# A change to a kernel

A Trainium2 kernel in raw Bass. Each change is traced through the code before it is run; then its result is given, and at the end why.

## The inputs

From the reference program:

~~~python
kernel_name = 'mk_gps_d1_gnn_r8_a1f707'
~~~

The reference program's inputs, by name, type and shape:

~~~text
x: float32 [1250, 512]
src: int32 [40000]
dst: int32 [40000]
edge_attr_20: float32 [40000, 20]
edge_attr_3: float32 [40000, 3]
edge_weight: float32 [40000]
L0_gnn_W_in2f_s: float32 [128, 128]
L0_gnn_W_in2f_v: float32 [128, 128]
L0_gnn_Wf1: float32 [20, 128]
L0_gnn_bf1: float32 [128]
L0_gnn_Wf2: float32 [128, 768]
L0_gnn_bf2: float32 [768]
L0_gnn_W1_s: float32 [256, 128]
L0_gnn_W1_v: float32 [256, 128]
L0_gnn_W2_s: float32 [128, 128]
L0_gnn_W2_v: float32 [128, 128]
L0_mix_Wq: float32 [512, 512]
L0_mix_bq: float32 [512]
L0_mix_Wk: float32 [512, 512]
L0_mix_bk: float32 [512]
L0_mix_Wv: float32 [512, 512]
L0_mix_bv: float32 [512]
L0_mix_Wo: float32 [512, 512]
L0_mix_bo: float32 [512]
L0_mix_gamma: float32 [512]
L0_mix_beta: float32 [512]
L0_ffn_router_w: float32 [8, 512]
L0_ffn_w_gate: float32 [8, 512, 1024]
L0_ffn_w_up: float32 [8, 512, 1024]
L0_ffn_w_down: float32 [8, 1024, 512]
~~~

## The kernel

This version passes the check below. Parts that the changes do not touch are left out, as marked.

~~~python
from contextlib import ExitStack
import concourse.bass as bass
from concourse import mybir
import numpy as np
F32 = mybir.dt.float32
BF16 = mybir.dt.bfloat16
I32 = mybir.dt.int32
U32 = mybir.dt.uint32
ALU = mybir.AluOpType
ACT = mybir.ActivationFunctionType
AX = mybir.AxisListType
P = 128
N, D = 1250, 512
NC_, CR = 10, 125
DJ = D // P
E = 40000
EP, EC = 125, 320
assert EP * EC == E
EF = E // P
# ... lines 20 to 28 left out
NG = -(-N // P)
TS = P // W
NB = NG * TS
assert N <= W * NB
DIV_S = 16
DIV_M = -(-2 ** DIV_S // NB)
assert N * DIV_M < 2 ** 24 and all((n * DIV_M) >> DIV_S == n // NB for n in range(N))
# ... lines 36 to 41 left out
SCOLS = -(-SMAX // P)
# ... lines 43 to 49 left out
GR = 16
GT = P // GR
ZG = -(-(NB + 1) * GT // P)
ZR = NB * GR // P
ZI = ZG + ZR
H = 8
# ... lines 56 to 62 stand in the diff
EPS = 1e-5
COLS = [(0, 500), (500, 500), (1000, 250)]
BIG = 3.0e38
C_ID, C_TRI, C_IOTA = 0, P, 2 * P
C_REV = C_IOTA + NB
C_ONE = C_REV + EX
# ... lines 69 to 79 left out
NCONST = C_DUMP + NBLK + 1
def constants():
# ... lines 82 to 85 left out
    c[:, C_REV:C_REV + EX] = EX - np.arange(EX)
# ... lines 87 to 89 left out
    c[:, C_DUMP:] = N + np.arange(P * (NBLK + 1)).reshape(P, NBLK + 1) % P
# ... lines 91 to 107 left out
class Chain:
    def __init__(self, eng, sem):
        self.eng, self.sem, self.n = eng, sem, 0
    def __call__(self, ins):
        self.n += 1
        ins.then_inc(self.sem, 1)
        self.eng.wait_ge(self.sem, self.n)
def gps_layer(nc, t, out):
    ctx = ExitStack()
    with ctx:
        def sb(name, shape, dt=F32):
            return ctx.enter_context(nc.sbuf_tensor(name, shape, dt))
        def sem(name):
            return ctx.enter_context(nc.semaphore(name))
        table = nc.dram_tensor("node_table", (N, D), F32, kind="Internal").ap()
        edge_list = nc.dram_tensor("edge_list", ((NT + ZG * GR + ZR) * P, RECW), F32, kind="Internal").ap()
        z_rows = nc.dram_tensor("z_rows", (N + P, D), F32, kind="Internal").ap()
        slot_list = nc.dram_tensor("slot_list", ((NBLK + 1) * BLK, 2), F32, kind="Internal").ap()
        acc = nc.dram_tensor("out_sums", (N + P, D), F32, kind="Internal").ap()
        psum = ctx.enter_context(nc.psum_tensor("psum", [P, 8 * 512], F32))
        bank = [psum[:, i * 512:(i + 1) * 512] for i in range(8)]
        const = sb("const", [P, NKEEP])
        ident = const[:, C_ID:C_ID + P]
        xrow = sb("xrow", [P, NC_, D])
        stats = sb("stats", [P, NC_, 6])
        mv = sb("mv", [P, NC_, 2])
        rstd = sb("rstd", [P, NC_])
        small = sb("small", [P, 4])
        st_group = sb("st_group", [1, SCOLS * P], I32)
        scratch = sb("scratch", [P, TS * SCOLS * P])
        st_tile = scratch[0:1, :].bitcast(I32).rearrange("p (j s) -> p j s", j=TS)
        passes = sb("passes", [1, 1], I32)
        perm = sb("perm", [1, NB], I32)
        pair = sb("pair", [P, 2, NC_, 2])
# ... lines 142 to 148 stand in the diff
        w1 = sb("w1", [P, 4, P])
        w2 = sb("w2", [P, 2, P])
        routw = sb("routw", [P, DJ, EX])
        passed, front_over = sem("passed"), sem("front_over")
        BY_ACT = 3
        at_a, at_v = {}, {}
        def wait_alone(eng, s, value):
            eng.wait_ge(s, value)
            eng.sem_inc(passed, 1)
# ... lines 158 to 165 left out
        with ExitStack() as inner:
            def sbi(name, shape, dt=F32):
                return inner.enter_context(nc.sbuf_tensor(name, shape, dt))
            to_i = sbi("to_i", [P, EK], I32)
            sconst = sbi("sconst", [P, NCONST - NKEEP])
            at_i = sbi("at_i", [P, EK], I32)
            at_f = sbi("at_f", [P, EK])
            bk = sbi("bk", [P, EK], BF16)
            from_i = sbi("from_i", [P, EK], I32)
# ... lines 175 to 180 left out
            place = sbi("place", [P, EK], I32)
            tri_b, sel_b, col_b = sbi("tri_b", [P, P], BF16), sbi("sel_b", [P, NB], BF16), sbi("col_b", [P, P + NB - 1], BF16)
            cnt_i, nt, off, end = sbi("edges_i", [P, 1], I32), sbi("nt", [P, 1]), sbi("off", [P, 1]), sbi("end", [P, 1])
# ... lines 184 to 186 left out
            tail_i, rest_i, zero_at = sbi("tail_i", [P, ZI], I32), sbi("rest_i", [P, ZI], I32), sbi("zero_at", [P, ZI], I32)
# ... lines 188 to 191 left out
            ns, ends, first = sbi("ns", [P, NG]), sbi("ends", [P, NG]), sbi("first", [P, NG])
# ... lines 193 to 198 left out
            dump = sbi("dump", [P, NBLK + 1, 2])
# ... lines 200 to 207 left out
            ks = sbi("ks", [P, 2, D])
            xT = sbi("xT", [P, DJ, N])
            xn = sbi("xn", [P, NC_, D])
            wq, wk, wv, wo = (sbi(n, [P, DJ, D]) for n in ("wq", "wk", "wv", "wo"))
            rows = sbi("rows", [P, 5, D])
# ... lines 213 to 216 left out
            qT = spare[:, 0:DJ * N].rearrange("p (m n) -> p m n", m=DJ)
            ke = spare[:, DJ * N:DJ * N + 2 * D].rearrange("p (a d) -> p a d", a=2)
            kt_ = sbi("kt_", [P, 2, D])
# ... lines 220 to 237 left out
            var_ready, root_done, mean_s, pe_s = (sem(n_) for n_ in ("var_ready", "norm_root", "norm_done", "turned"))
# ... lines 239 to 271 left out
            def offsets(eng, g):
                if g == 0:
                    eng.wait_ge(tabs_done, 1)
                return {(g, j): eng.value_load(perm[0:1, g * TS + j:g * TS + j + 1], min_val=0, max_val=NB - 1) for j in range(TS)}
            assert PROJ_END <= NQ
            if True:
                @block.sync
                def _(sp):
                    flat = lambda n: t[n].rearrange("p t -> (p t)")
                    main = lambda n: flat(n)[0:P * EF].rearrange("(p t) -> p t", t=EF)
                    last = lambda n: flat(n)[P * EF:E].rearrange("(p t) -> p t", t=1)
# ... lines 283 to 285 left out
                    sp.dma_start(to_i[:ELAST, EF:EK], last("src")).then_inc(load_s, 16)
# ... lines 287 to 301 left out
                    sp.dma_start(from_i[:ELAST, EF:EK], last("dst")).then_inc(load_e, 16)
# ... lines 303 to 307 left out
                    for u in range(NQ):
# ... lines 309 to 313 left out
                        if u == KEYS_IN:
# ... lines 315 to 317 left out
                            for i, n in enumerate(("bk", "bv", "bo", "gamma", "beta")):
                                sp.dma_start(rows[:, i, :], t[n].to_broadcast([P, D])).then_inc(load_m, 16)
                        if u == ZEROS_OUT:
                            sp.wait_ge(quad_mm, u)
                            sp.dma_start(z_rows[N:N + P, :], zeros[:, 0:D]).then_inc(zeros_out, 16)
                            sp.dma_start(acc[N:N + P, :], zeros[:, 0:D]).then_inc(zeros_out, 16)
                            sp.wait_ge(dump_made, 1)
                            sp.dma_start(slot_list.rearrange("(p b) o -> p (b o)", p=P), dump[:].rearrange("p b o -> p (b o)")).then_inc(zeros_out, 16)
                        if u == QUERIES_IN:
# ... lines 327 to 330 left out
                            sp.dma_start(bias[:], t["bf2"].to_broadcast([P, D])).then_inc(load_w, 16)
# ... lines 332 to 375 left out
                def _(pe):
# ... lines 377 to 438 left out
                    def kv_sums(c):
                        pe.wait_ge(v_rows, c + 1)
                        pe.wait_ge(ks_rows, c + 1)
                        for g in range(DJ):
                            ins = nc.tensor.matmul(bank[4 + g // 2][:, (g % 2) * 256:(g % 2) * 256 + P + 1], ks[:CR, c % 2, g * P:(g + 1) * P],
                                                   vs[:CR, c % 2, g, 0:P + 1], start=(c == 0 and g % 2 == 0), stop=(c == NC_ - 1),
                                                   skip_group_check=True)
# ... lines 446 to 541 left out
                def _(act):
# ... lines 543 to 547 left out
                    def copy_edges(g):
# ... lines 549 to 555 left out
                        nc.scalar.copy(fT[:, g % 2, 0:n_, :], TQ[:, 0:n_ * P].rearrange("p (i e) -> p i e", e=P)).then_inc(f_done, 1)
# ... lines 557 to 574 left out
                    def copy_table(c):
# ... lines 576 to 578 left out
                        nc.scalar.mul(tab[:CR, c % 2, :], bank[2][:CR, :], float(P) ** -0.5).then_inc(table_copied, 1)
# ... lines 580 to 597 left out
                    def copy_o(c):
# ... lines 599 to 603 left out
                        nc.scalar.copy(aoT[:, c % 2, :, :], bank[2][:, 0:DJ * CR].rearrange("p (j n) -> p j n", j=DJ)).then_inc(o_turned, 1)
# ... lines 605 to 613 left out
                    nc.scalar.copy(sel_b[:], sconst[:, C_SEL - NKEEP:C_SEL - NKEEP + NB]).then_inc(cast_s, 1)
# ... lines 615 to 642 left out
                def _(dve):
# ... lines 644 to 653 left out
                    def weights_b(g):
# ... lines 655 to 661 left out
                        nc.vector.tensor_tensor(cc[:, g % 2, 0:n_, 1:4], r[:, :, RY:RY + 3], rc[:, 0:n_].unsqueeze(2).to_broadcast([P, n_, 3]),
                                                ALU.mult).then_inc(cc_done, 1)
                    def equal(u):
# ... lines 665 to 668 left out
                        nc.vector.tensor_tensor(eq[:, u % 2, 0:n_], iota.to_broadcast([P, n_, W]),
                                                at_f[:, u * QC:u * QC + n_].unsqueeze(2).to_broadcast([P, n_, W]), ALU.is_equal).then_inc(eq_done, 1)
                    def record(u):
# ... lines 672 to 679 left out
                        nc.vector.tensor_tensor(r[:, :, RO:RDST].rearrange("p j (v w) -> p j v w", v=4),
                                                eq[:, u % 2, 0:n_].unsqueeze(2).to_broadcast([P, n_, 4, W]),
                                                cc[:, u // FG % 2, u % FG * QC:u % FG * QC + n_, :].unsqueeze(3).to_broadcast([P, n_, 4, W]), ALU.mult).then_inc(hot_done, 1)
# ... lines 683 to 692 left out
                    def ranks():
                        h_ = P // 2
# ... lines 695 to 704 left out
                    def tables():
# ... lines 706 to 734 left out
                        nc.vector.tensor_tensor(tb[:, 0:TS, :].rearrange("p j s -> p s j"), t_lo[:], t_hi[:], ALU.mult).then_inc(tabs_s, 1)
# ... lines 736 to 813 left out
                    for b in range(NB):
                        nc.vector.tensor_scalar(member[:, b, :], bk[:], float(b), None, ALU.is_equal).then_inc(member_s, 1)
# ... lines 816 to 823 left out
                    nc.vector.tensor_copy(nt[:], cnt_i[:]).then_inc(counted, 1)
# ... lines 825 to 855 left out
                    nc.vector.tensor_copy(dump[:, :, 0].bitcast(I32), sconst[:, C_DUMP - NKEEP:C_DUMP - NKEEP + NBLK + 1]).then_inc(dump_made, 1)
                    dve.wait_ge(load_e, 16 * 2)
                    for u in range(NQ + 1):
# ... lines 859 to 884 left out
                        if u in NORM_AT:
                            dve.wait_ge(root_done, 1)
                            for c in NORM_AT[u]:
                                nc.vector.tensor_scalar(xn[:CR, c, :], xrow[:CR, c, :], mv[:CR, c, 0:1], rstd[:CR, c:c + 1],
                                                        ALU.subtract, ALU.mult).then_inc(mean_s, 1)
# ... lines 890 to 893 left out
                        if u == TABS_AT:
# ... lines 895 to 897 left out
                            nc.vector.tensor_scalar(st_group[:], TAB[TS][0:1, 0:SCOLS * P], float(NG - 1), None, ALU.min).then_inc(tabs_done, 1)
# ... lines 899 to 920 left out
                    dve.sem_inc(front_over, 1)
        w_ctx = ctx.enter_context(ExitStack())
        halves = [w_ctx.enter_context(nc.sbuf_tensor(n_, [P, max(3 * DJ * HID, NG * 8 * P)], F32)) for n_ in ("shared0", "shared")]
        shared0, shared = halves
        wgate, wup, wdown = ([h_[:, i_ * DJ * HID:(i_ + 1) * DJ * HID].rearrange("p (j h) -> p j h", j=nj) for h_ in halves]
                             for i_, nj in enumerate((DJ, DJ, HM)))
        w_in_s = [sem(f"expert_loaded{u}") for u in range(2)]
# ... lines 928 to 930 left out
        with ExitStack() as agg_ctx:
            agg = shared[:, 0:NG * 8 * P].rearrange("p (g c) -> p g c", g=NG)
            with ExitStack() as edge_ctx:
# ... lines 934 to 950 left out
                if True:
                    @block.sync
                    def _(sp):
# ... lines 954 to 962 left out
                        def fetch(u, tiles):
                            for j in range(TS):
                                sp.dma_start(er[:, u, j, :], edge_list[bass.ds(tiles[j] * P, P), :]).then_inc(rec_in[u], 16)
# ... lines 966 to 976 left out
                    def _(pool):
                        n = n_passes(pool)
                        def gather(k):
                            ix = er[:, k // TS, k % TS, RDST:RDST + 1].bitcast(U32)
                            nc.gpsimd.indirect_dma_start(out=gat[:, k % G, :], out_offset=None, in_=table,
                                                         in_offset=bass.IndirectOffsetOnAxis(ap=ix, axis=0)).then_inc(gathered[k % G], 16)
# ... lines 983 to 994 left out
                    def _(act):
                        n = n_passes(act)
                        def copy_hidden(u, st):
                            act.wait_ge(turned_h, st + 1)
                            act.wait_ge(w_mm, st * TS + TS)
                            nc.scalar.copy(hT[:, u % 2, :], TP[u % 2][:]).then_inc(h_done, 1)
                        def seed(k, q):
                            if not (isinstance(q, int) and q < TS):
                                act.wait_ge(made, q * 2 - 2 * (TS - 1))
                            nc.scalar.copy(WP[k % TS][:], bias[:]).then_inc(seeded, 1)
                        def store_sums(st):
# ... lines 1006 to 1008 left out
                            nc.scalar.copy(agg[:, bass.ds(b, 1), :].rearrange("p b c -> p (b c)"), SUMS).then_inc(sums_read, 1)
                        act.sem_inc(sums_read, 1)
# ... lines 1011 to 1026 left out
                    def _(dve):
                        n = n_passes(dve)
                        def messages(k, q, st, landed):
# ... lines 1030 to 1033 left out
                            nc.vector.tensor_tensor(m[:, 0:8:7, :], g[:, 0:P].unsqueeze(1).to_broadcast([P, 2, P]),
                                                    w[:, 0:2 * P].rearrange("p (a f) -> p a f", a=2), ALU.mult).then_inc(made, 1)
                            nc.vector.tensor_tensor(m[:, 1:7, :].rearrange("p (a i) f -> p a i f", a=2),
                                                    g[:, P:D].rearrange("p (i f) -> p i f", i=3).unsqueeze(1).to_broadcast([P, 2, 3, P]),
                                                    w[:, 2 * P:4 * P].rearrange("p (a f) -> p a f", a=2).unsqueeze(2).to_broadcast([P, 2, 3, P]),
                                                    ALU.mult).then_inc(made, 1)
# ... lines 1040 to 1048 left out
                    def _(pe):
                        n = n_passes(pe)
                        def turn_hidden(u, st, landed):
                            pe.wait_ge(rec_in[u], landed)
                            for j in range(TS):
                                ins = nc.tensor.transpose(TP[u % 2][:, j * P:(j + 1) * P], er[:, u, j, 0:P], ident)
                            ins.then_inc(turned_h, 1)
                        def filters(k):
                            nc.tensor.matmul(WP[k % TS][:], hT[:, (k // TS) % 2, (k % TS) * P:(k % TS + 1) * P], wf2[:],
                                             start=False, stop=True, skip_group_check=True).then_inc(w_mm, 1)
                        def sums(u, st):
                            pe.wait_ge(made, st * (2 * TS) + 2 * TS)
                            pe.wait_ge(sums_read, st + 1)
                            for j in range(TS):
                                nc.tensor.matmul(SUMS[j * W:(j + 1) * W, 0:4 * P], er[:, u, j, RO:RO + W],
                                                 msg[:, (u % 2) * TS + j, 0:4, :].rearrange("p c f -> p (c f)"),
                                                 start=False, stop=True, skip_group_check=True)
                            for v in range(1, 4):
                                for j in range(TS):
                                    ins = nc.tensor.matmul(SUMS[j * W:(j + 1) * W, 4 * P:8 * P].rearrange("w (c f) -> w c f", f=P)[:, 0:v + 1:v, :],
                                                           er[:, u, j, RO + v * W:RO + (v + 1) * W],
                                                           msg[:, (u % 2) * TS + j, 3 + v:8:4 - v, :],
                                                           start=False, stop=(v == 3), skip_group_check=True)
                            ins.then_inc(summed, 1)
                        pe.sem_inc(w_mm, 2 * TS)
                        pe.sem_inc(summed, 2)
                        pe.wait_ge(front_over, 1)
                        for k in range(TS):
                            nc.tensor.matmul(WP[k][:], ident, wf2[:], start=True, stop=True)
                        pe.wait_ge(msg_clear, 1)
                        for k in range(2):
                            ins = nc.tensor.matmul(SUMS[:, k * 4 * P:(k + 1) * 4 * P], ident, msg[:, 0, 0:4, :].rearrange("p c f -> p (c f)"),
                                                   start=True, stop=True)
                        ins.then_inc(opened, 1)
                        for st in range(2):
                            turn_hidden(st, st, 16 * TS)
# ... lines 1085 to 1088 left out
                        with pe.Fori(0, n) as it:
                            for u in range(NU):
# ... lines 1091 to 1097 left out
                                turn_hidden((u + 2) % NU, st + 2, it * (16 * TS) + 16 * TS * (1 + (u + 2) // NU))
# ... lines 1099 to 1103 left out
            with nc.Block() as block:
                def place_sums(copy, at, i, g, half_, done):
                    src = bank[i % 4 * 2 + half_][:].rearrange("p (c j w) -> p c w j", c=4, j=TS)
                    for j in range(TS):
                        ins = copy(aggT[:].rearrange("p c (w b) -> p c w b", b=NB)[:, half_ * 4:half_ * 4 + 4, :, bass.ds(at[g, j], 1)], src[:, :, :, j:j + 1])
                    ins.then_inc(done, 1)
                @block.sync
                def _(sp):
# ... lines 1112 to 1116 left out
                    for w, view, nj in w_views:
                        sp.dma_start(w[0], view[:, 0:nj, :]).then_inc(w_in_s[0], 16)
                @block.vector
                def _(dve):
                    a, b = float(2 * P) ** -0.5, float(P) ** -0.5
                    def part(g):
                        nc.vector.tensor_tensor(agg[:, g, :], agg[:, g, :], agg[:, g - 1, :], ALU.subtract).then_inc(parted, 1)
# ... lines 1124 to 1131 left out
                    nc.vector.tensor_scalar(w1[:, 0, :], w1[:, 0, :], Y0 * a, None, ALU.mult)
                    nc.vector.tensor_scalar(w1[:, 1, :], w1[:, 1, :], a / float(np.sqrt(3.0)), None, ALU.mult)
                    nc.vector.tensor_scalar(w1[:, 2, :], w1[:, 2, :], a, None, ALU.mult)
                    nc.vector.tensor_scalar(w1[:, 3, :], w1[:, 3, :], Y0 * a, None, ALU.mult)
                    nc.vector.tensor_scalar(w2[:], w2[:], b, None, ALU.mult).then_inc(w_scaled, 1)
                @block.tensor
                def _(pe):
                    for i, g in enumerate(reversed(range(NG))):
# ... lines 1140 to 1143 left out
                        for c in range(8):
                            ins = nc.tensor.transpose(psum[:, (i % 4) * 1024 + c * P:(i % 4) * 1024 + (c + 1) * P], agg[:, g, c * P:(c + 1) * P], ident)
                        ins.then_inc(agg_turned, 1)
                @block.scalar
                def _(act):
                    for i, g in enumerate(reversed(range(NG))):
                        act.wait_ge(agg_turned, i + 1)
                        place_sums(nc.scalar.copy, at_a, i, g, 0, placed_a)
                        if g < BY_ACT:
                            place_sums(nc.scalar.copy, at_a, i, g, 1, placed_c)
            with ExitStack() as node_ctx:
                def sbn(name, shape, dt=F32):
                    return node_ctx.enter_context(nc.sbuf_tensor(name, shape, dt))
                sT = sbn("sT", [P, N])
                vT = sbn("vT", [P, 3, N])
                z = sbn("z", [P, ZB, D])
# ... lines 1160 to 1174 stand in the diff
                    "node_mm", "node_copied", "node_soft", "node_s_done", "node_s_steps"))
                g_mm, x2_done, z_done, z_turn, z_turned, l_mm = (sem(n_) for n_ in ("gnn_mm", "x2_done", "z_done", "z_turn", "z_turned", "logits_mm"))
                z_out, nchain, d_done, e_done, m_done, p_mm2 = (sem(n_) for n_ in (
                    "z_out", "node_chain", "gap_done", "gap_exp", "choices", "prefix_mm"))
                z_out = [z_out] + [sem(f"z_out{i}") for i in range(1, ZB)]
# ... lines 1180 to 1184 left out
                with nc.Block() as block:
                    @block.sync
                    def _(sp):
                        sp.dma_start(tok[:CR, :], t["token_cols"]).then_inc(tok_in, 16)
                        for w, view, nj in w_views:
                            sp.dma_start(w[1], view[:, nj:2 * nj, :]).then_inc(w_in_s[1], 16)
# ... lines 1191 to 1199 left out
                    def _(pe):
# ... lines 1201 to 1221 left out
                        def turn(c):
                            pe.wait_ge(z_done, c + 1)
                            if c >= 2:
                                pe.wait_ge(z_turned, c - 1)
                            for j in range(DJ):
                                ins = nc.tensor.transpose(bank[4 + c % 2][:, j * CR:(j + 1) * CR], z[:CR, c % ZB, j * P:(j + 1) * P],
                                                          const[:CR, C_ID:C_ID + CR])
                            ins.then_inc(z_turn, 1)
                        def logits(c):
                            pe.wait_ge(z_turned, c + 1)
                            for j in range(DJ):
                                ins = nc.tensor.matmul(bank[6][:CR, c * EX:(c + 1) * EX], zc[:, c % 2 * DJ + j, :], routw[:, j, :],
# ... lines 1234 to 1239 left out
                        for c in range(NC_ + 2):
                            if c + 2 < NC_:
                                second_layer(c + 2)
                            if 1 <= c <= NC_:
                                turn(c - 1)
# ... lines 1245 to 1249 left out
                        by_e = mtot[:CR].rearrange("p c e -> p e c")
                        nc.tensor.matmul(bank[5][:, 0:NC_ * EX], const[:CR, C_ONE:C_ONE + P], by_e, start=True, stop=True).then_inc(p_mm2, 1)
                        nc.tensor.matmul(bank[7][:CR, 0:NC_ * EX], const[:CR, C_TRI:C_TRI + CR], by_e, start=True, stop=True).then_inc(p_mm2, 1)
                    @block.scalar
                    def _(act):
                        nc.scalar.preload_act_table_set("natural_log_exp_and_others")
                        def layer(k):
                            n0, nn = COLS[k]
                            for o in range(OUTS):
# ... lines 1259 to 1261 left out
                                if o:
                                    nc.scalar.copy(vT[:, o - 1, n0:n0 + nn], ps).then_inc(n_copied, 1)
# ... lines 1264 to 1273 left out
                        def copy_turned(c):
                            act.wait_ge(z_turn, c + 1)
                            if c >= 2:
                                act.wait_ge(l_mm, c - 1)
                            nc.scalar.copy(zc[:, c % 2 * DJ:(c % 2 + 1) * DJ, :], bank[4 + c % 2][:, 0:DJ * CR].rearrange("p (j n) -> p j n", j=DJ)).then_inc(z_turned, 1)
# ... lines 1279 to 1286 left out
                        for c in range(NC_):
                            if c + 1 < NC_:
                                root(c + 1)
                            if c >= 1:
                                copy_turned(c - 1)
                            if c == AT:
                                layer(2)
                        copy_turned(NC_ - 1)
                        act.wait_ge(d_done, 1)
                        nc.scalar.activation(dd[:CR, :], dd[:CR, :], ACT.Exp).then_inc(e_done, 1)
                    @block.vector
                    def _(dve):
                        link = Chain(dve, nchain)
# ... lines 1300 to 1305 stand in the diff
                        nc.vector.tensor_copy(tok_b[:CR], tok_2[:CR])
                        for k in range(2):
                            nc.vector.tensor_copy(pair[:CR, k, :, 0].bitcast(I32), tok[:CR, :])
                        def soft(k):
                            n0, nn = COLS[k]
                            dve.wait_ge(s_soft, k + 1)
                            nc.vector.scalar_tensor_tensor(sT[:, n0:n0 + nn], s_r[:, 0:nn], LOG2, s_l[:, 0:nn],
                                                           ALU.subtract, ALU.add).then_inc(s_done, 1)
                        def residual(c):
                            dve.wait_ge(g_mm, c + 1)
                            ps = bank[2 + c % 2][:CR, :]
                            xs, xv = xrow[:CR, c, 0:P], xrow[:CR, c, P:D].rearrange("p (d i) -> p i d", i=3)
                            nc.vector.tensor_tensor(xs, xs, ps[:, 0:P], ALU.add)
                            nc.vector.tensor_tensor(xv, xv, ps[:, P:D].rearrange("p (i d) -> p i d", i=3), ALU.add).then_inc(x2_done, 1)
# ... lines 1320 to 1323 left out
                        def normalise(c):
# ... lines 1325 to 1328 left out
                            nc.vector.tensor_scalar(z[:CR, c % ZB, :], xrow[:CR, c, :], mv[:CR, c, 0:1], rstd[:CR, c:c + 1],
                                                    ALU.subtract, ALU.mult).then_inc(z_done, 1)
# ... lines 1331 to 1341 left out
                        R_ = [CR, NC_, EX]
                        rev = const[:CR, C_REV:C_REV + EX].unsqueeze(1).to_broadcast(R_)
                        def first_max(lg_, m, k):
                            link(nc.vector.tensor_reduce(m[:CR, :], lg_, AX.X, ALU.max))
                            link(nc.vector.tensor_tensor(t1[:CR], lg_, m[:CR, :].unsqueeze(2).to_broadcast(R_), ALU.is_equal))
                            link(nc.vector.tensor_tensor(t2[:CR], t1[:CR], rev, ALU.mult))
                            link(nc.vector.tensor_reduce(mx[:CR, :], t2[:CR], AX.X, ALU.max))
                            link(nc.vector.tensor_tensor(oh[:CR, k], t2[:CR], mx[:CR, :].unsqueeze(2).to_broadcast(R_), ALU.is_equal))
                        lg = bank[6][:CR, 0:NC_ * EX].rearrange("p (c e) -> p c e", c=NC_)
                        first_max(lg, m1, 0)
                        link(nc.vector.scalar_tensor_tensor(lg2[:CR], oh[:CR, 0], -BIG, lg, ALU.mult, ALU.add))
                        first_max(lg2[:CR], m2, 1)
                        nc.vector.tensor_tensor(mtot[:CR], oh[:CR, 0], oh[:CR, 1], ALU.add).then_inc(m_done, 1)
                        nc.vector.tensor_tensor(dd[:CR], m2[:CR], m1[:CR], ALU.subtract).then_inc(d_done, 1)
# ... lines 1356 to 1371 stand in the diff
                        dve.wait_ge(e_done, 1)
                        link(nc.vector.tensor_scalar(mx[:CR], dd[:CR], 1.0, None, ALU.add))
                        link(nc.vector.reciprocal(pair[:CR, 0, :, 1], mx[:CR]))
                        link(nc.vector.tensor_tensor(pair[:CR, 1, :, 1], dd[:CR], pair[:CR, 0, :, 1], ALU.mult))
        with ExitStack() as inner:
            def sbi(name, shape, dt=F32):
                return inner.enter_context(nc.sbuf_tensor(name, shape, dt))
            ids = sbi("ids", [P, 2])
            to = sbi("to", [P, 2])
            first_ids = sbi("first_ids", [P, 2], I32)
            near = sbi("near", [P, 2, NC_])
            rank_in = sbi("rank_in", [P, 2, NC_])
            pick = sbi("pick", [P, 2, NC_, P], BF16)
# ... lines 1385 to 1412 stand in the diff
                @block.gpsimd
                def _(pool):
                    nb = n_blocks(pool)
                    pool.sem_inc(turned, 1)
                    def enter(n0, n1):
                        for n_ in range(n0, n1):
                            k, c = n_ // NC_, n_ % NC_
                            nc.gpsimd.indirect_dma_start(
                                out=slot_list, out_offset=bass.IndirectOffsetOnAxis(ap=slots[:CR, k, c:c + 1].bitcast(U32), axis=0),
                                in_=pair[:CR, k, c, :], in_offset=None).then_inc(y_out, 16)
                    def gather(ix):
                        nc.gpsimd.indirect_dma_start(out=zb[:], out_offset=None, in_=z_rows,
                                                     in_offset=bass.IndirectOffsetOnAxis(ap=ix.bitcast(U32), axis=0)).then_inc(z_in, 16)
                    def give(waited):
                        wait_alone(pool, gated, waited)
                        nc.gpsimd.indirect_dma_start(out=acc, out_offset=bass.IndirectOffsetOnAxis(ap=to[:, 0:1].bitcast(U32), axis=0),
                                                     in_=yo[:], in_offset=None, compute_op=ALU.add).then_inc(y_out, 16)
# ... lines 1430 to 1434 left out
                    pool.wait_ge(turned, 2)
                    gather(first_ids[:, 1:2])
                    enter(6, 2 * NC_)
                    pool.wait_ge(y_out, LISTED)
                    with pool.Fori(2, nb + 1) as b:
                        wait_alone(pool, turned, b + 1)
                        pool.dma_start(ids[:], slot_list[bass.ds(b * BLK, BLK), :]).then_inc(ids_in, 16)
                        wait_alone(pool, y_out, b * 16 + (LISTED - 32))
                        pool.dma_start(to[:], slot_list[bass.ds(b * BLK - 2 * BLK, BLK), :]).then_inc(to_in, 16)
                        wait_alone(pool, ids_in, b * 16 - 16)
# ... lines 1445 to 1447 left out
                    wait_alone(pool, y_out, nb * 16 + (LISTED - 16))
                    pool.dma_start(to[:], slot_list[bass.ds(nb * BLK - BLK, BLK), :]).then_inc(to_in, 16)
# ... lines 1450 to 1452 left out
                def _(pe):
                    def first_tokens(n_):
                        for c in range(NC_):
                            if c % (NC_ // 2) == 0:
                                pe.wait_ge(picked_s, 2 * n_ + 1 + c // (NC_ // 2))
                            for k in range(2):
                                ins = nc.tensor.matmul(bank[5 + n_][:, 0:1], pick[:CR, n_, c, :], tok_b[:CR, c, k:k + 1],
                                                       start=(c == 0 and k == 0), stop=(c == NC_ - 1 and k == 1))
# ... lines 1461 to 1491 stand in the diff
                    nc.scalar.activation(rstd[:CR, :], rstd[:CR, :], ACT.Silu)
# ... lines 1493 to 1501 stand in the diff
                    wait_alone(act, y_out, nb * 16 + LISTED)
                    flat = lambda a: a.rearrange("n d -> (n d)").rearrange("(a b) -> a b", a=80)
                    act.dma_start(flat(out), flat(acc[0:N, :])).then_inc(stored, 16)
                    act.wait_ge(stored, 16)
# ... lines 1506 to 1512 stand in the diff
                    def turn(landed):
                        dve.wait_ge(z_in, landed)
                        for i in range(BLK // W):
                            for q in range(P // W):
                                ins = nc.vector.transpose(zN[q * W:(q + 1) * W, :, i * W:(i + 1) * W],
                                                          zb[i * W:(i + 1) * W, :].rearrange("t (j p) -> t j p", j=DJ)[:, :, q * W:(q + 1) * W])
                        ins.then_inc(turned, 1)
                    def picks(n_):
                        for h_ in range(2):
                            c0, c1 = h_ * NC_ // 2, (h_ + 1) * NC_ // 2
                            R_ = [CR, c1 - c0, P]
                            nc.vector.tensor_tensor(pick[:CR, n_, c0:c1, :], const[:CR, C_RANK:C_RANK + P].unsqueeze(1).to_broadcast(R_),
                                                    rank_in[:CR, n_, c0:c1].unsqueeze(2).to_broadcast(R_), ALU.is_equal).then_inc(picked_s, 1)
                    def in_block(n_):
                        link(nc.vector.scalar_tensor_tensor(near[:CR], slot_f[:CR], float(BLK), slot_f[:CR], ALU.is_le, ALU.mult))
# ... lines 1528 to 1532 left out
                    link(nc.vector.tensor_scalar(slot_f[:CR], slot_f[:CR], -float(BLK), 0.0, ALU.add, ALU.max))
# ... lines 1534 to 1537 left out
                        nc.vector.tensor_copy(first_ids[:, n_:n_ + 1], bank[5 + n_][:, 0:1]).then_inc(ids_found, 1)
                    turn(16)
                    copy_turned(2)
                    def gate(b):
                        dve.wait_ge(y_bank, b + 2)
                        dve.wait_ge(y_out, b * 16 + LISTED)
# ... lines 1544 to 1559 stand in the diff
                    gate(nb - 1)
def _by_component(w):
    return np.ascontiguousarray(np.stack([w[:P]] + [w[P + i::3] for i in range(3)], axis=1))
def kernel(**inputs):
    import concourse.bacc as bacc
    from concourse.bass_utils import run_bass_kernel_spmd
# ... lines 1566 to 1569 left out
    four = lambda w: np.ascontiguousarray(np.stack([w[:, 0, :, 0], w[:, 1, :, 0], w[:, 1, :, 1], w[:, 0, :, 1]], axis=1).reshape(w.shape[0], D))
    host = {
        "consts": constants(), "x": a["x"], "records": records.reshape(EP, EC, REC),
        "src": a["src"].reshape(EP, EC), "dst": a["dst"].reshape(EP, EC),
        "token_cols": np.ascontiguousarray(np.arange(N, dtype=np.int32).reshape(NC_, CR).T),
# ... lines 1575 to 1577 left out
        "routw": np.ascontiguousarray(a["L0_ffn_router_w"].T.reshape(DJ, P, EX).transpose(1, 0, 2)),
        "wq": _by_component(a["L0_mix_Wq"]), "wk": _by_component(a["L0_mix_Wk"]), "wv": _by_component(a["L0_mix_Wv"]),
        "wo": np.ascontiguousarray(a["L0_mix_Wo"].reshape(DJ, P, D).transpose(1, 0, 2)),
        "bq": np.ascontiguousarray(a["L0_mix_bq"].reshape(DJ, P).T),
    }
    for n in ("bk", "bv", "bo", "gamma", "beta"):
        host[n] = a["L0_mix_" + n].reshape(1, D)
# ... lines 1585 to 1593 left out
    out = nc.dram_tensor("out_x", (N, D), F32, kind="ExternalOutput").ap()
# ... lines 1595 to 1597 left out
~~~

## The check

Each version is built for the chip and then run in the instruction-level simulator with its race detector on. The run must end, and the outputs must be finite and agree with the reference within bounds. A version can fail by a data race, a semaphore race, a deadlock, NaN or inf, wrong values, a read of memory that it has not written, or a refusal by the build. The simulator fills memory that was never written with NaN and refuses most reads of bytes that still belong to an earlier tile.

## Change 1, to the kernel above

~~~diff
--- before.py
+++ after.py
@@ -56,7 +56,8 @@
 EX, HID = 8, 1024
 HM = HID // P
 BLK = 128
-NBLK = 2 * N // BLK + EX
+HALF = BLK // 2
+NBLK = 2 * N // BLK + 3 * EX + 2
 LOG2 = float(np.log(2.0))
 Y0 = float(1.0 / np.sqrt(4.0 * np.pi))
 Y1 = float(np.sqrt(3.0 / (4.0 * np.pi)))
@@ -142,7 +143,7 @@
         slot_f = sb("slot_f", [P, 2, NC_])
         slots = sb("slots", [P, 2, NC_], I32)
         tok_b = sb("tok_b", [P, NC_, 2], BF16)
-        starts = sb("starts", [1, EX + 1], I32)
+        starts = sb("starts", [1, 2 * EX + 1], I32)
         bias = sb("bias", [P, D])
         wf2 = sb("wf2", [P, D])
         w_in = sb("w_in", [P, 2, P])
@@ -1160,15 +1161,18 @@
                 zc = sbn("zc", [P, 2 * DJ, CR])
                 s_r, s_l = scratch[:, 0:500], scratch[:, 500:1000]
                 RT = [P, NC_, EX]
-                lg2, t1, t2, mtot, pos = (scratch[:, 1000 + i * NC_ * EX:1000 + (i + 1) * NC_ * EX].rearrange("p (c e) -> p c e", c=NC_)
-                                          for i in range(5))
+                lg2, t1, t2, mtot, pos, pos_2 = (scratch[:, 1000 + i * NC_ * EX:1000 + (i + 1) * NC_ * EX].rearrange("p (c e) -> p c e", c=NC_)
+                                          for i in range(6))
                 oh, prod = sbn("oh", [P, 2, NC_, EX]), sbn("prod", [P, 2, NC_, EX])
                 m1, m2, mx, dd = (sbn(n_, [P, NC_]) for n_ in ("m1", "m2", "mx", "dd"))
                 zero80 = sbn("zero80", [P, NC_ * EX])
                 before = sbn("before", [P, NC_ * EX + 1])
                 cnt_i = sbn("cnt_i", [P, EX], I32)
                 cnt_f, off_e = sbn("cnt_f", [P, EX]), sbn("off_e", [P, EX])
-                start_f = sbn("start_f", [P, EX + 1])
+                start_f = sbn("start_f", [P, 2 * EX + 1])
+                share = sbn("share", [P, EX + 1])
+                runs = sbn("runs", [P, EX, 2])
+                low, high = sbn("low", [P, EX]), sbn("high", [P, EX])
                 tok = sbn("tok", [P, NC_], I32)
                 tok_2 = sbn("tok_2", [P, NC_, 2], I32)
                 n_mm, n_copied, s_soft, s_done, s_step = (sem(n_) for n_ in (
@@ -1300,6 +1304,7 @@
                         nc.vector.memset(zero80[:], 0.0)
                         nc.vector.memset(before[:, 0:1], 0.0)
                         nc.vector.memset(start_f[:, 0:1], 0.0)
+                        nc.vector.memset(share[:, 0:1], 0.0)
                         dve.wait_ge(tok_in, 16)
                         nc.vector.tensor_scalar(tok_2[:CR, :, 0], tok[:CR, :], 0xFFE0, None, ALU.bitwise_and)
                         link(nc.vector.tensor_scalar(tok_2[:CR, :, 1], tok[:CR, :], 0x1F, None, ALU.bitwise_and))
@@ -1356,16 +1361,34 @@
                         dve.wait_ge(p_mm2, 1)
                         link(nc.vector.tensor_tensor_scan(before[:, 1:], bank[5][:, 0:NC_ * EX], zero80[:], 0.0, ALU.add, ALU.max))
                         link(nc.vector.tensor_tensor(cnt_f[:], before[:, NC_:NC_ * EX + 1:NC_], before[:, 0:NC_ * EX:NC_], ALU.subtract))
-                        link(nc.vector.tensor_scalar(cnt_i[:], cnt_f[:], 1.0, float(BLK - 1), ALU.max, ALU.add))
-                        link(nc.vector.tensor_scalar(cnt_i[:], cnt_i[:], BLK.bit_length() - 1, None, ALU.arith_shift_right))
+                        link(nc.vector.tensor_scalar(cnt_i[:], cnt_f[:], 1.0, float(HALF - 1), ALU.max, ALU.add))
+                        link(nc.vector.tensor_scalar(cnt_i[:], cnt_i[:], HALF.bit_length() - 1, None, ALU.arith_shift_right))
                         link(nc.vector.tensor_copy(cnt_f[:], cnt_i[:]))
-                        link(nc.vector.tensor_tensor_scan(start_f[:, 1:], cnt_f[:], zero80[:, 0:EX], 0.0, ALU.add, ALU.max))
-                        link(nc.vector.scalar_tensor_tensor(off_e[:], start_f[:, 0:EX], float(BLK), before[:, 0:NC_ * EX:NC_], ALU.mult, ALU.subtract))
+                        link(nc.vector.tensor_tensor_scan(low[:], cnt_f[:], zero80[:, 0:EX], 0.0, ALU.add, ALU.max))
+                        link(nc.vector.tensor_copy(cnt_i[:], low[:]))
+                        link(nc.vector.tensor_scalar(cnt_i[:], cnt_i[:], 1, None, ALU.bitwise_and))
+                        nc.vector.tensor_scalar(share[:, EX:], cnt_i[:, EX - 1:], -1.0, None, ALU.mult)
+                        nc.vector.tensor_scalar(runs[:, :, 1], cnt_i[:], -1.0, 2.0, ALU.mult, ALU.add)
+                        link(nc.vector.tensor_scalar(share[:, 1:EX], cnt_i[:, 0:EX - 1], -1.0, 2.0, ALU.mult, ALU.add))
+                        link(nc.vector.tensor_tensor(cnt_f[:], cnt_f[:], share[:, 0:EX], ALU.subtract))
+                        link(nc.vector.tensor_tensor(cnt_f[:], cnt_f[:], share[:, 1:], ALU.subtract))
+                        link(nc.vector.tensor_scalar(runs[:, :, 0], cnt_f[:], 0.5, 1.0, ALU.mult, ALU.max))
+                        link(nc.vector.tensor_tensor_scan(start_f[:, 1:], runs[:].rearrange("p e k -> p (e k)"), zero80[:, 0:2 * EX], 0.0, ALU.add, ALU.max))
                         nc.vector.tensor_copy(starts[:], start_f[0:1, :])
+                        nc.vector.tensor_scalar(low[:], share[:, 0:EX], 1.0, None, ALU.subtract)
+                        link(nc.vector.scalar_tensor_tensor(high[:], runs[:, :, 0], 2.0, share[:, 0:EX], ALU.mult, ALU.add))
+                        nc.vector.tensor_scalar(high[:], high[:], 1.0, None, ALU.add)
+                        nc.vector.scalar_tensor_tensor(off_e[:], share[:, 0:EX], -0.5, start_f[:, 0:2 * EX:2], ALU.mult, ALU.add)
                         dve.wait_ge(p_mm2, 2)
                         by_c = lambda a: a.rearrange("p (e c) -> p c e", c=NC_)
                         link(nc.vector.tensor_tensor(pos[:CR], by_c(bank[7][:CR, 0:NC_ * EX]), by_c(before[:CR, 0:NC_ * EX]), ALU.add))
-                        link(nc.vector.tensor_tensor(pos[:CR], pos[:CR], off_e[:CR, :].unsqueeze(1).to_broadcast(R_), ALU.add))
+                        each = lambda a: a.unsqueeze(1).to_broadcast(R_)
+                        link(nc.vector.tensor_tensor(pos[:CR], pos[:CR], each(before[:CR, 0:NC_ * EX:NC_]), ALU.subtract))
+                        nc.vector.scalar_tensor_tensor(pos_2[:CR], each(off_e[:CR, :]), float(BLK), pos[:CR], ALU.mult, ALU.add)
+                        nc.vector.scalar_tensor_tensor(t1[:CR], pos[:CR], 1.0 / HALF, each(low[:CR, :]), ALU.mult, ALU.is_lt)
+                        link(nc.vector.scalar_tensor_tensor(t2[:CR], pos[:CR], 1.0 / HALF, each(high[:CR, :]), ALU.mult, ALU.is_ge))
+                        link(nc.vector.tensor_tensor(t2[:CR], t2[:CR], t1[:CR], ALU.subtract))
+                        link(nc.vector.scalar_tensor_tensor(pos[:CR], t2[:CR], float(HALF), pos_2[:CR], ALU.mult, ALU.add))
                         link(nc.vector.tensor_tensor(prod[:CR], oh[:CR], pos[:CR].unsqueeze(1).to_broadcast([CR, 2, NC_, EX]), ALU.mult))
                         link(nc.vector.tensor_reduce(slot_f[:CR], prod[:CR], AX.X, ALU.add))
                         nc.vector.tensor_copy(slots[:CR], slot_f[:CR])
@@ -1385,28 +1408,29 @@
             zb = sbi("zb", [P, D])
             zT = sbi("zT", [P, DJ, BLK])
             zN = sbi("zN", [P, DJ, BLK])
-            sg = sbi("sg", [P, 4, BLK])
-            hid = sbi("hid", [P, HM, BLK])
+            sg = sbi("sg", [P, 2, D])
+            hid = sbi("hid", [P, 2, D])
+            hidT = sbi("hidT", [P, HM, BLK])
             yo = sbi("yo", [P, D])
             yraw = sbi("yraw", [P, D])
-            ids_in, z_in, turned, zt_done, gu_mm, silu_done, hid_slots, y_mm, y_bank, y_out = (sem(n_) for n_ in (
-                "ids_loaded", "tokens_gathered", "tokens_turned", "tokens_copied", "gate_up_mm", "silu_done", "hidden_slots",
+            ids_in, z_in, turned, zt_done, gu_mm, silu_done, hid_done, hid_turned, hid_copied, y_mm, y_bank, y_out = (sem(n_) for n_ in (
+                "ids_loaded", "tokens_gathered", "tokens_turned", "tokens_copied", "gate_up_mm", "silu_done", "hidden_done", "hidden_turned_b", "hidden_copied_b",
                 "down_mm", "down_bank", "down_added"))
             LISTED = 16 * 2 * NC_
-            GATE_AT, TURN_M = 5, 3
             gated = sem("gated")
             picked_s, ids_mm, ids_found, to_in, stored = (sem(n_) for n_ in (
                 "first_tokens_picked", "first_tokens_mm", "first_tokens_found", "targets_loaded", "stored"))
             echain = sem("expert_chain")
             with nc.Block() as block:
-                GU = bank[1:3]
+                GATE, UP, Y, TURNED = (bank[0], bank[2]), (bank[1], bank[3]), bank[4], (bank[7], bank[5])
+                LAST_RUN = 2 * EX - 1
                 def n_blocks(eng):
-                    return eng.value_load(starts[0:1, EX:EX + 1], min_val=EX, max_val=NBLK)
+                    return eng.value_load(starts[0:1, LAST_RUN:LAST_RUN + 1], min_val=LAST_RUN, max_val=NBLK)
                 @block.sync
                 def _(sp):
                     with sp.Fori(0, EX // 2 - 1) as e2:
                         for u in range(2):
-                            end = sp.value_load(starts[0:1, bass.ds(e2 * 2 + (u + 1), 1)], min_val=1, max_val=NBLK)
+                            end = sp.value_load(starts[0:1, bass.ds(e2 * 4 + (2 * u + 2), 1)], min_val=1, max_val=NBLK)
                             wait_alone(sp, y_mm, end)
                             for w, view, nj in w_views:
                                 sp.dma_start(w[u][:, :, :], view[:, bass.ds((e2 * 2 + (u + 2)) * nj, nj), :]).then_inc(w_in_s[u], 16)
@@ -1461,31 +1485,57 @@
                         ins.then_inc(ids_mm, 1)
                     first_tokens(0)
                     first_tokens(1)
-                    with pe.Fori(0, EX // 2) as e2:
+                    def run_blocks(at, after, parts):
+                        first = pe.value_load(starts[0:1, at], min_val=0, max_val=NBLK)
+                        end = pe.value_load(starts[0:1, after], min_val=1, max_val=NBLK)
+                        with pe.Fori(first, end) as b:
+                            def hidden(dest, w, h_):
+                                for j in range(DJ):
+                                    for lo, hi, u in parts:
+                                        ins = nc.tensor.matmul(dest[lo:hi, :], zT[:, j, lo:hi], w[u][:, j, h_ * D:(h_ + 1) * D],
+                                                               start=(j == 0), stop=(j == DJ - 1), skip_group_check=True)
+                                ins.then_inc(gu_mm, 1)
+                            def turn_hidden(h_):
+                                pe.wait_ge(hid_done, b * 2 + (h_ + 1))
+                                for q in range(DJ):
+                                    ins = nc.tensor.transpose(TURNED[h_][:, q * BLK:(q + 1) * BLK], hid[:, h_, q * P:(q + 1) * P], ident)
+                                ins.then_inc(hid_turned, 1)
+                            def down(m):
+                                for lo, hi, u in parts:
+                                    ins = nc.tensor.matmul(Y[lo:hi, :], hidT[:, m, lo:hi], wdown[u][:, m, :],
+                                                           start=(m == 0), stop=(m == HM - 1), skip_group_check=True)
+                                if m == HM - 1:
+                                    ins.then_inc(y_mm, 1)
+                            pe.wait_ge(zt_done, b + 1)
+                            hidden(GATE[0], wgate, 0)
+                            hidden(UP[0], wup, 0)
+                            hidden(GATE[1], wgate, 1)
+                            turn_hidden(0)
+                            hidden(UP[1], wup, 1)
+                            pe.wait_ge(hid_copied, b * 2 + 1)
+                            pe.wait_ge(y_bank, b + 1)
+                            for m in range(HM // 2 - 1):
+                                down(m)
+                            turn_hidden(1)
+                            down(HM // 2 - 1)
+                            pe.wait_ge(hid_copied, b * 2 + 2)
+                            for m in range(HM // 2, HM):
+                                down(m)
+                    def alone(u):
+                        return [(0, BLK, u)]
+                    def beside(u):
+                        return [(0, HALF, u), (HALF, BLK, 1 - u)]
+                    pe.wait_ge(w_in_s[0], 48)
+                    with pe.Fori(0, EX // 2 - 1) as e2:
                         for u in range(2):
-                            first = pe.value_load(starts[0:1, bass.ds(e2 * 2 + u, 1)], min_val=0, max_val=NBLK)
-                            end = pe.value_load(starts[0:1, bass.ds(e2 * 2 + (u + 1), 1)], min_val=1, max_val=NBLK)
-                            wait_alone(pe, w_in_s[u], e2 * 48 + 48)
-                            with pe.Fori(first, end) as b:
-                                pe.wait_ge(zt_done, b + 1)
-                                def down(m):
-                                    pe.wait_ge(hid_slots, b * HM + (m + 3))
-                                    if m == 0:
-                                        pe.wait_ge(y_bank, b + 1)
-                                    ins = nc.tensor.matmul(bank[4][:], hid[:, m, :], wdown[u][:, m, :], start=(m == 0), stop=(m == HM - 1))
-                                    if m == HM - 1:
-                                        ins.then_inc(y_mm, 1)
-                                for m in range(HM):
-                                    pe.wait_ge(hid_slots, b * HM + (m + 1))
-                                    for w, o in ((wgate, 0), (wup, BLK)):
-                                        for j in range(DJ):
-                                            ins = nc.tensor.matmul(GU[m % 2][:, o:o + BLK], w[u][:, j, m * P:(m + 1) * P], zT[:, j, :],
-                                                                   start=(j == 0), stop=(j == DJ - 1))
-                                    ins.then_inc(gu_mm, 1)
-                                    if m >= 2:
-                                        down(m - 2)
-                                for m in (HM - 2, HM - 1):
-                                    down(m)
+                            run_blocks(bass.ds(e2 * 4 + 2 * u, 1), bass.ds(e2 * 4 + (2 * u + 1), 1), alone(u))
+                            wait_alone(pe, w_in_s[1 - u], e2 * 48 + 48 * (u + 1))
+                            run_blocks(bass.ds(e2 * 4 + (2 * u + 1), 1), bass.ds(e2 * 4 + (2 * u + 2), 1), beside(u))
+                    k = LAST_RUN - 3
+                    run_blocks(slice(k, k + 1), slice(k + 1, k + 2), alone(0))
+                    pe.wait_ge(w_in_s[1], 48 * EX // 2)
+                    run_blocks(slice(k + 1, k + 2), slice(k + 2, k + 3), beside(0))
+                    run_blocks(slice(k + 2, k + 3), slice(k + 3, k + 4), alone(1))
                 @block.scalar
                 def _(act):
                     nb = n_blocks(act)
@@ -1493,9 +1543,11 @@
                     act.sem_inc(y_bank, 1)
                     act.sem_inc(gated, 1)
                     with act.Fori(0, nb) as b:
-                        for m in range(HM):
-                            act.wait_ge(gu_mm, b * HM + (m + 1))
-                            nc.scalar.activation(sg[:, m % 4, :], GU[m % 2][:, 0:BLK], ACT.Silu).then_inc(silu_done, 1)
+                        for h_ in range(2):
+                            act.wait_ge(gu_mm, b * 4 + (2 * h_ + 1))
+                            nc.scalar.activation(sg[:, h_, :], GATE[h_][:], ACT.Silu).then_inc(silu_done, 1)
+                            act.wait_ge(hid_turned, b * 2 + (h_ + 1))
+                            nc.scalar.copy(hidT[:, h_ * DJ:(h_ + 1) * DJ, :], TURNED[h_][:].rearrange("p (q n) -> p q n", q=DJ)).then_inc(hid_copied, 1)
                         act.wait_ge(y_mm, b + 1)
                         act.wait_ge(gated, b + 1)
                         nc.scalar.copy(yraw[:], bank[4][:]).then_inc(y_bank, 1)
@@ -1506,7 +1558,6 @@
                 @block.vector
                 def _(dve):
                     nb = n_blocks(dve)
-                    dve.sem_inc(hid_slots, 2)
                     def copy_turned(blocks):
                         dve.wait_ge(turned, blocks)
                         nc.vector.tensor_copy(zT[:], zN[:]).then_inc(zt_done, 1)
@@ -1544,16 +1595,14 @@
                         dve.wait_ge(to_in, b * 16 + 16)
                         nc.vector.tensor_scalar(yo[:], yraw[:], to[:, 1:2], None, ALU.mult).then_inc(gated, 1)
                     def block_(b, last):
-                        for m in range(HM):
-                            if m == HM - 1:
-                                dve.wait_ge(gu_mm, b * HM + HM)
-                                copy_turned(b + 3)
-                            if m == TURN_M:
-                                turn(b * 16 + 32)
-                            if m == GATE_AT and last is not None:
-                                gate(last)
-                            dve.wait_ge(silu_done, b * HM + (m + 1))
-                            nc.vector.tensor_tensor(hid[:, m, :], sg[:, m % 4, :], GU[m % 2][:, BLK:2 * BLK], ALU.mult).then_inc(hid_slots, 1)
+                        if last is not None:
+                            gate(last)
+                        turn(b * 16 + 32)
+                        for h_ in range(2):
+                            dve.wait_ge(silu_done, b * 2 + (h_ + 1))
+                            dve.wait_ge(gu_mm, b * 4 + (2 * h_ + 2))
+                            nc.vector.tensor_tensor(hid[:, h_, :], sg[:, h_, :], UP[h_][:], ALU.mult).then_inc(hid_done, 1)
+                        copy_turned(b + 3)
                     block_(0, None)
                     with dve.Fori(1, nb) as b:
                         block_(b, b - 1)
~~~

### Trace

1. Hunks in order.
 - NBLK goes 27 → 19+24+2 = 45, with HALF = 64; it sizes `dump`, the dump columns of the constants, and `slot_list`.
 - `starts` grows to 17 entries.
 - Node tiles: `pos_2` in `scratch`, and new `start_f[17]`, `share[9]`, `runs[8,2]`, `low`, `high`.
 - One memset of `share[:,0:1]`.
 - Router arithmetic: counts in halves, runs of blocks, slot positions.
 - Expert tiles: `sg`, `hid` [P,2,512], `hidT` [P,8,128]; semaphores `hid_done`, `hid_turned`, `hid_copied`; banks GATE 0/2, UP 1/3, Y 4, TURNED 7/5.
 - SP: `end` read at index e2*4+2u+2.
 - PE: `run_blocks`, with `alone` and `beside` parts.
 - ACT: two silus and two copies per block. DVE: `hid_slots` removed, `block_` reordered.

2. Scratch. `pos_2` ends at column 1000+6*80 = 1480. The width is TS*SCOLS*P. With W=32, TS=P//W=4, so the width is a multiple of 512. The old code already needed 1400, so it is at least 1536. It fits. `zero80` has 80 columns and 16 are read.

3. Do the runs hold every token? Let h = ceil(max(cnt,1)/64), p_e = parity of the running sum, share[0]=0, share[e+1]=2-p_e, share[8]=-p_7. h_e-share[e]-share[e+1] is even because h_e ≡ p_e+p_(e-1), so the factor 0.5 is exact. `runs[:,:,0]` takes a maximum of 1, so capacity share[e]+2R+share[e+1] is at least h. Every run has at least one block. `starts[15]` is the end of run 14, expert 7 alone; the 16th run is not executed.

4. Is 45 enough? The sum of h is at most (2500+8*64)/64, so 47. Total blocks are about 24 plus the clamp corrections, each at most 2, so at most 40. The minimum is 8+7 = 15, equal to `min_val=LAST_RUN`. `slot_list` has 46*128 rows and iteration b=nb reads up to (nb+1)*128. In bounds. `dump` rows are p*46+b, matching the rearrange.

5. Slot positions, S = start_f[2e], pos from 0.
 - share=1: off=S-0.5, pos 0 → 128S-64, the upper half of block S-1. low=0, no correction.
 - share=2: off=S-1, low=1. pos 0 → 128S-128-64 = 128(S-2)+64; pos 64 → 128(S-1)+64; pos 128 → 128S.
 - Tail: pos = 64(share+2R) lands at the next block's lower half. One half later `high` adds 64 and it lands at the lower half of the block after.
 `beside(u)` uses weights u for rows 0:64 and 1-u for 64:128, the same convention. Whether `C_TRI` is strict is not printed; the old `slots = start*BLK + pos` without subtraction points to counting from 0.

6. DVE dependencies in the router. `share[:,EX:]` and `runs[:,:,1]` are unlinked, but the linked `share[:,1:EX]` follows before any reader. `low` and `starts` precede the linked `high`. `high += 1` and `off_e` precede two links on `pos`. `t1` and `pos_2` precede the linked `t2`; both are read afterwards. `pos` is rewritten only after that link. Closed by the chain waits.

7. Weights. SP reads starts[2e+2], the end of the beside run after expert e, waits `y_mm` for it and loads e+2 into w[u]: e = 0..5. PE at e2=0: w_in_s[0] ≥ 48, alone(0); w_in_s[1] ≥ 48, beside(0); alone(1); w_in_s[0] ≥ 96 for expert 2, beside(1). Expert 2's load needs only the end of beside(0). At e2=2 the last wait is 96+96=192, four loads. The tail waits w_in_s[1] ≥ 48*8/2 = 192, also four loads. Runs 12, 13, 14 use indices 12..15. No cycle.

8. Matmuls. `zT[:, j, lo:hi]` as stationary has 64 or 128 columns, the moving operand 512 fp32, output one bank. In `beside` the two groups interleave in one bank, each with its own start. Does the second start clear the first group's bits? By the Trainium skill's PSUM page a zero region is the bank times the 32-partition quadrants written; rows 0-63 and 64-127 share none. Closed. `hidT[:, h*4+q]` holds units (4h+q)*128+p, which is what `wdown[:, m, :]` expects.

9. PE, ACT and DVE counts, block 0. PE: gu_mm 1, 2, 3; turn_hidden(0) waits hid_done 1; gu_mm 4; waits hid_copied 1 and y_bank 1 (initial increment); down 0-2; hid_done 2; turn; down 3; hid_copied 2; down 4-7; y_mm 1. ACT: gu_mm 1, silu 1, hid_turned 1, copy 1, gu_mm 3, silu 2, hid_turned 2, copy 2, y_mm 1. DVE: silu 1 and gu 2, silu 2 and gu 4. All reachable.
 Block 1: GATE[0] and UP[0] are rewritten after PE waited hid_done 2 of block 0; TURNED banks after hid_copied 1 and 2; `sg` after gu_mm 5, which follows hid_done 2; `hid` after gu_mm 6, which follows the transposes; `hidT` after hid_turned 3, which follows all of block 0's down matmuls. `zT` is rewritten after gu_mm 4b+4, the last hidden matmul. Last block: the same counts with b=nb-1.

10. `gate(last)` now stands before `turn`. Block 1: gate(0) needs y_bank 2 (ACT after y_mm 1), y_out LISTED, to_in 16. Pool's iteration 2 needs turned 3, given by block 0's turn(32), and issues `to` before anything that needs gated 2. Then turn(48) needs the third gather, in that same iteration; whether the hidden lines put it before or after `give`, gate(0) has already run. Iteration nb needs turned nb+1, from block nb-2. No cycle.

11. `copy_turned` reads `zN`, and now the next `turn` writes `zN` with no wait tied to that copy: z_in and the gate's waits do not depend on that copy's zt_done. Is this a race? It is a later write after an earlier read on one engine. The Vector queue is strict FIFO and the skill's Vector page warns of unsynchronised read-after-write, also noting that a next operation may start early when not held. Here the copy streams each element forward and the later transposes start behind it; the reverse hazard is not described. It remains a small risk. The other direction, `zN` read after written, has `wait_ge(turned, b+3)`.

12. Bank 5: `first_tokens(0)` writes it, DVE reads it into `first_ids`, and TURNED[1] overwrites after hid_done 2, later on DVE. Fine.

13. Duplicate targets. A beside block carries two experts, so a token choosing e and e+1 could appear twice in one accumulating scatter; the skill's DMA page says one addend is then lost. Slots follow token order: the lower half holds the last tokens of e, the upper half the first of e+1. With about 312 tokens per expert, the tail is at most 128 high-numbered tokens and the head at most 128 low-numbered, roughly above 740 against below 512. An overlap needs experts smaller than that, or tokens spread unevenly over the order. Possible on other inputs, unlikely here. Dump ids stay distinct within 128 rows.

14. Space. Expert tiles: 22,528 bytes for the eight big ones plus `pick` 5,120, about 28 KB. The node phase already holds sT 5,000, vT 15,000, z at least 4,096, zc 4,000 and over 2 KB more, so it is the larger. Growth there is under 300 bytes. Two extra semaphores.

15. Weighing: counts, slots, banks and weights close. Residual risks are the `zN` overwrite (step 11) and duplicates (step 13). The riskiest new access is the two-group bank in `beside`, closed by disjoint quadrants. The forecast is a pass.

Verdict before the run: it passes the check (chance of passing: 77 in 100).

### Result

The version failed with a data race.

~~~text
RaceCondition: Single-core race (core 0)
WRITE(zN) without proper synchronization with prior op READ(zN) which is DVE instruction #1774, but this WRITE is only synchronized with DVE instructions through #1773.
Prior Instruction I-10182 : DVE TensorCopy wait:S[tokens_turned]>=2 out=[dt.float32@zT_set:[[512, 128], [1, 512]]] in=[dt.float32@zN_set:[[512, 128], [1, 512]]]  update:S[tokens_copied]++1
Current Instruction I-10184 : DVE StreamTranspose wait:S[tokens_gathered]>=32 out=[dt.float32@zN_set:[[512, 32], [128, 4], [1, 32]]] in=[dt.float32@zb_set:[[512, 32], [128, 4], [1, 32]]] 
~~~

## Trying a fix

Step 11 found it: instruction #1774, I-10182, is `copy_turned(2)` reading `zN`; I-10184 is block 0's `turn(32)`, synchronized only through #1773. Every `turn` in `block_` needs the preceding copy's `zt_done`, count `b + 1`, so one wait there serves all blocks.

~~~diff
--- before.py
+++ after.py
@@ -1598,4 +1598,5 @@
                         if last is not None:
                             gate(last)
+                        dve.wait_ge(zt_done, b + 1)
                         turn(b * 16 + 32)
                         for h_ in range(2):
~~~

`copy_turned(2)` raises `zt_done` to 1 and block b's copy raises it to b+2, so each wait for b+1 counts the latest read of `zN` and nothing later. That copy precedes the wait on the same queue, so no cycle arises, and no space is added. What remains is a fault hidden behind this first block: duplicate targets in a `beside` scatter, or a slip in the new bank order. Those counts were recounted and close. Chance of passing: 85 in 100.

The patched version passed the check.

The pass confirms that the `zN` overwrite was the fault reported and that no other printed wait needed mending for this check; the patched version was not run on a chip. The wait cures the ordering and keeps the whole change. Another place would be `turn` after block b's first `silu_done` wait, which also carries `zt_done`.

## Why change 1 failed

By the race report, a place later in the DVE queue does not order a write after an earlier read. Before the change, `turn` stood behind the `silu_done` waits of m = 0 to 2; those silus follow `gu_mm`, which follows PE's wait on `zt_done`. Harm on a chip is unclear: the report comes from the simulator's race detector.

The trace in hindsight. Step 11 found the exact pair, "the next `turn` writes `zN` with no wait tied to that copy", then called it "a small risk" because the Vector queue is FIFO and the copy streams ahead; step 15 carried that into its forecast of a pass. That took issue order for completion. The printed code argued otherwise: `Chain` makes DVE wait on its own semaphore after each linked operation. Listing the waits lost with the removed loop would have shown the gap in block 0, where `last` is None, and in later blocks too, since `gate`'s waits do not cover the copy, as step 11 had noted.

Step 10 traced the moved `turn` only for deadlock, not for what ordered its write.

Step 13's duplicate-target concern was not reported, and the patched version keeps the same layout; the pass on these inputs does not settle it for others.

To carry over. When a change moves a DVE write or drops waits in front of it, find for the buffer's last DVE reader a wait that still precedes the write and follows that reader's completion, directly or through another engine, or an explicit drain between the two. In a loop, check every iteration, the first included, where optional calls may be skipped; FIFO order on the queue does not satisfy the race detector.
